# Eight one-hot lookup tables instead of seven, with a reordered start-up of table loading, splitting and one-hot building, and a rearranged tail of the last two tiles

A Trainium2 kernel in raw Bass, reviewed for correctness before it was run.

## The reference

~~~python
import numpy as np
import jax
import jax.numpy as jnp
def _softmax(x, axis=-1):
    return jax.nn.softmax(x, axis=axis)
def _gelu(x):
    return jax.nn.gelu(x, approximate=True)
def _silu(x):
    return jax.nn.silu(x)
def _sigmoid(x):
    return jax.nn.sigmoid(x)
def _layernorm(x, axis=-1, eps=1e-05):
    m = jnp.mean(x, axis=axis, keepdims=True)
    v = jnp.var(x, axis=axis, keepdims=True)
    return (x - m) / jnp.sqrt(v + eps)
def _scatter_add(tgt, idx, src, axis=0):
    return tgt.at[idx].add(src)
def _segment_sum(src, seg, n):
    return jax.ops.segment_sum(src, seg, n)
kernel_name = 'mk_dlrm_tower_d1_rec_r8_55f27a'
def setup_inputs(seed: int=0):
    np.random.seed(seed)
    _w = jnp.asarray
    def _rec_inputs():
        import jax
        import jax.numpy as jnp
        _tk = jax.random.key(seed)
        ids = jnp.stack([jax.random.randint(jax.random.fold_in(_tk, 200 + f), (2048,), 0, v, jnp.int32) for f, v in enumerate([1000, 1000, 12500, 1000, 1250, 125000, 1250, 12500, 1000, 1250, 12500, 1000, 12500, 1000, 1250, 1000, 1250, 12500, 1000, 12500, 1000, 1250, 12500, 1250, 1000, 1000])], axis=1)
        tbl_0 = 0.05 * jax.random.normal(jax.random.fold_in(_tk, 500 + 0), (1000, 128), jnp.float32)
        tbl_1 = 0.05 * jax.random.normal(jax.random.fold_in(_tk, 500 + 1), (1000, 128), jnp.float32)
        tbl_2 = 0.05 * jax.random.normal(jax.random.fold_in(_tk, 500 + 2), (12500, 128), jnp.float32)
        tbl_3 = 0.05 * jax.random.normal(jax.random.fold_in(_tk, 500 + 3), (1000, 128), jnp.float32)
        tbl_4 = 0.05 * jax.random.normal(jax.random.fold_in(_tk, 500 + 4), (1250, 128), jnp.float32)
        tbl_5 = 0.05 * jax.random.normal(jax.random.fold_in(_tk, 500 + 5), (125000, 128), jnp.float32)
        tbl_6 = 0.05 * jax.random.normal(jax.random.fold_in(_tk, 500 + 6), (1250, 128), jnp.float32)
        tbl_7 = 0.05 * jax.random.normal(jax.random.fold_in(_tk, 500 + 7), (12500, 128), jnp.float32)
        tbl_8 = 0.05 * jax.random.normal(jax.random.fold_in(_tk, 500 + 8), (1000, 128), jnp.float32)
        tbl_9 = 0.05 * jax.random.normal(jax.random.fold_in(_tk, 500 + 9), (1250, 128), jnp.float32)
        tbl_10 = 0.05 * jax.random.normal(jax.random.fold_in(_tk, 500 + 10), (12500, 128), jnp.float32)
        tbl_11 = 0.05 * jax.random.normal(jax.random.fold_in(_tk, 500 + 11), (1000, 128), jnp.float32)
        tbl_12 = 0.05 * jax.random.normal(jax.random.fold_in(_tk, 500 + 12), (12500, 128), jnp.float32)
        tbl_13 = 0.05 * jax.random.normal(jax.random.fold_in(_tk, 500 + 13), (1000, 128), jnp.float32)
        tbl_14 = 0.05 * jax.random.normal(jax.random.fold_in(_tk, 500 + 14), (1250, 128), jnp.float32)
        tbl_15 = 0.05 * jax.random.normal(jax.random.fold_in(_tk, 500 + 15), (1000, 128), jnp.float32)
        tbl_16 = 0.05 * jax.random.normal(jax.random.fold_in(_tk, 500 + 16), (1250, 128), jnp.float32)
        tbl_17 = 0.05 * jax.random.normal(jax.random.fold_in(_tk, 500 + 17), (12500, 128), jnp.float32)
        tbl_18 = 0.05 * jax.random.normal(jax.random.fold_in(_tk, 500 + 18), (1000, 128), jnp.float32)
        tbl_19 = 0.05 * jax.random.normal(jax.random.fold_in(_tk, 500 + 19), (12500, 128), jnp.float32)
        tbl_20 = 0.05 * jax.random.normal(jax.random.fold_in(_tk, 500 + 20), (1000, 128), jnp.float32)
        tbl_21 = 0.05 * jax.random.normal(jax.random.fold_in(_tk, 500 + 21), (1250, 128), jnp.float32)
        tbl_22 = 0.05 * jax.random.normal(jax.random.fold_in(_tk, 500 + 22), (12500, 128), jnp.float32)
        tbl_23 = 0.05 * jax.random.normal(jax.random.fold_in(_tk, 500 + 23), (1250, 128), jnp.float32)
        tbl_24 = 0.05 * jax.random.normal(jax.random.fold_in(_tk, 500 + 24), (1000, 128), jnp.float32)
        tbl_25 = 0.05 * jax.random.normal(jax.random.fold_in(_tk, 500 + 25), (1000, 128), jnp.float32)
        _rk = jax.random.fold_in(_tk, 7)
        r_dense_proj = -0.000520686 + 1.00062 * jax.random.normal(jax.random.fold_in(_rk, 101), (2048, 128), jnp.float32)
        W_top1 = 0.0405887 * jax.random.normal(jax.random.fold_in(_tk, 801), (607, 512), jnp.float32)
        W_top2 = 0.0441942 * jax.random.normal(jax.random.fold_in(_tk, 802), (512, 256), jnp.float32)
        W_top3 = 0.0625 * jax.random.normal(jax.random.fold_in(_tk, 803), (256, 1), jnp.float32)
        b_top1 = jnp.zeros((512,), jnp.float32)
        b_top2 = jnp.zeros((256,), jnp.float32)
        return (r_dense_proj, ids, tbl_0, tbl_1, tbl_2, tbl_3, tbl_4, tbl_5, tbl_6, tbl_7, tbl_8, tbl_9, tbl_10, tbl_11, tbl_12, tbl_13, tbl_14, tbl_15, tbl_16, tbl_17, tbl_18, tbl_19, tbl_20, tbl_21, tbl_22, tbl_23, tbl_24, tbl_25, W_top1, b_top1, W_top2, b_top2, W_top3)
    r_dense_proj, ids, tbl_0, tbl_1, tbl_2, tbl_3, tbl_4, tbl_5, tbl_6, tbl_7, tbl_8, tbl_9, tbl_10, tbl_11, tbl_12, tbl_13, tbl_14, tbl_15, tbl_16, tbl_17, tbl_18, tbl_19, tbl_20, tbl_21, tbl_22, tbl_23, tbl_24, tbl_25, W_top1, b_top1, W_top2, b_top2, W_top3 = _rec_inputs()
    def _L0_rec_setup():
        import jax, jax.numpy as jnp
        import numpy as np
        key = jax.random.key(seed)
        k1, k2 = jax.random.split(key)
        B, N_SPARSE, D = (2048, 26, 128)
        dense_proj = jax.random.normal(k1, (B, D), dtype=jnp.float32)
        sparse_embs = jax.random.normal(k2, (B, N_SPARSE, D), dtype=jnp.float32)
        return {'dense_proj': dense_proj, 'sparse_embs': sparse_embs}
    _L0_rec_all = _L0_rec_setup()
    _L0_rec_in = {k: v for k, v in _L0_rec_all.items() if k in ()}
    del _L0_rec_all
    return {'r_dense_proj': r_dense_proj, 'ids': ids, 'tbl_0': tbl_0, 'tbl_1': tbl_1, 'tbl_2': tbl_2, 'tbl_3': tbl_3, 'tbl_4': tbl_4, 'tbl_5': tbl_5, 'tbl_6': tbl_6, 'tbl_7': tbl_7, 'tbl_8': tbl_8, 'tbl_9': tbl_9, 'tbl_10': tbl_10, 'tbl_11': tbl_11, 'tbl_12': tbl_12, 'tbl_13': tbl_13, 'tbl_14': tbl_14, 'tbl_15': tbl_15, 'tbl_16': tbl_16, 'tbl_17': tbl_17, 'tbl_18': tbl_18, 'tbl_19': tbl_19, 'tbl_20': tbl_20, 'tbl_21': tbl_21, 'tbl_22': tbl_22, 'tbl_23': tbl_23, 'tbl_24': tbl_24, 'tbl_25': tbl_25, 'W_top1': W_top1, 'b_top1': b_top1, 'W_top2': W_top2, 'b_top2': b_top2, 'W_top3': W_top3}
def reference(r_dense_proj, ids, tbl_0, tbl_1, tbl_2, tbl_3, tbl_4, tbl_5, tbl_6, tbl_7, tbl_8, tbl_9, tbl_10, tbl_11, tbl_12, tbl_13, tbl_14, tbl_15, tbl_16, tbl_17, tbl_18, tbl_19, tbl_20, tbl_21, tbl_22, tbl_23, tbl_24, tbl_25, W_top1, b_top1, W_top2, b_top2, W_top3):
    import jax
    import jax.numpy as jnp
    def _L0_rec_ref(dense_proj, sparse_embs):
        import jax, jax.numpy as jnp
        import numpy as np
        all_vecs = jnp.concatenate([dense_proj[:, None, :], sparse_embs], axis=1)
        n = all_vecs.shape[1]
        interactions = jnp.einsum('bnd,bmd->bnm', all_vecs, all_vecs)
        rows, cols = np.triu_indices(n, k=1)
        interact_flat = interactions[:, rows, cols]
        return jnp.concatenate([dense_proj, interact_flat], axis=1)
    e = jnp.stack([tbl_0[ids[:, 0]], tbl_1[ids[:, 1]], tbl_2[ids[:, 2]], tbl_3[ids[:, 3]], tbl_4[ids[:, 4]], tbl_5[ids[:, 5]], tbl_6[ids[:, 6]], tbl_7[ids[:, 7]], tbl_8[ids[:, 8]], tbl_9[ids[:, 9]], tbl_10[ids[:, 10]], tbl_11[ids[:, 11]], tbl_12[ids[:, 12]], tbl_13[ids[:, 13]], tbl_14[ids[:, 14]], tbl_15[ids[:, 15]], tbl_16[ids[:, 16]], tbl_17[ids[:, 17]], tbl_18[ids[:, 18]], tbl_19[ids[:, 19]], tbl_20[ids[:, 20]], tbl_21[ids[:, 21]], tbl_22[ids[:, 22]], tbl_23[ids[:, 23]], tbl_24[ids[:, 24]], tbl_25[ids[:, 25]]], axis=1)
    z = _L0_rec_ref(r_dense_proj, e)
    z = z.reshape(z.shape[0], -1)
    h = jnp.concatenate([z, r_dense_proj], axis=1)
    h = jnp.maximum(h @ W_top1 + b_top1, 0.0)
    h = jnp.maximum(h @ W_top2 + b_top2, 0.0)
    y = h @ W_top3
    return y
_drawn_inputs = setup_inputs
def setup_inputs(seed=0):
    import zlib
    import numpy as np
    out = dict(_drawn_inputs(seed))
    spreads = {'b_top1': (0.0, 0.1), 'b_top2': (0.0, 0.1)}
    factors = {}
    for name, (base, spread) in spreads.items():
        noise = np.random.default_rng([zlib.crc32(name.encode()), seed]).standard_normal(out[name].shape)
        drawn = base * np.exp(spread * noise) if base else spread * noise
        out[name] = jnp.asarray(drawn.astype(out[name].dtype))
    for name, factor in factors.items():
        out[name] = (out[name] * factor).astype(out[name].dtype)
    return out
~~~

## The kernel before

This version passed the check below.

~~~python
from contextlib import ExitStack
import numpy as np
import concourse.bass as bass
from concourse import mybir
F32 = mybir.dt.float32
F32R = mybir.dt.float32r
I32 = mybir.dt.int32
ACT = mybir.ActivationFunctionType
ALU = mybir.AluOpType
P = 128
D = 128
TABLES = 26
VECS = TABLES + 1
LOOKUPS = 7
LOOK_ROWS = 1000
LOOK_K = 125
LOOK_CH = LOOK_ROWS // LOOK_K
UNIT_CH = LOOK_CH // 2
GATHERS = TABLES - LOOKUPS
ROWS = 1 + GATHERS
ROW = 28
HALF = ROW // 2
FOLD = HALF - 1
QUAD = 32
PAIRS = VECS * (VECS - 1) // 2
CHUNKS = 3
CHUNK = PAIRS // CHUNKS
GROUP = 4
GROUPS = -(-ROWS // GROUP)
DVE_GROUPS = (1, 3)
ACT_GROUPS = (0, 2, 4)
GRAM_PARTS = (0, 6, 11, 16, 21, 26, 32)
H1, H2 = 512, 256
def pair_rows(fields):
    vector = [0] + [1 + f for f in fields]
    rows = []
    for i in range(FOLD):
        for p in range(VECS):
            a, b = (p, i + HALF) if p < i + HALF else (i, p - FOLD)
            a, b = sorted((vector[a], vector[b]))
            rows.append(a * VECS - a * (a + 1) // 2 + b - a - 1)
    return np.array(rows)
def build(nc, dense, ids, look_ids, tables, look_tables, w1_dense, w1_pairs, b1, w2, b2, w3,
          fold_mask, identity, row_numbers, out):
    batch = dense.shape[0]
    tiles = batch // P
    pairs = tiles // 2
    assert tiles % 2 == 0 and pairs >= 3 and len(tables) == GATHERS and GROUPS == 5
    PAIR = 2 * P
    with ExitStack() as ctx:
        def sb(name, shape, dt=F32):
            return ctx.enter_context(nc.sbuf_tensor(name, shape, dt))
        def psum(name, shape):
            return ctx.enter_context(nc.psum_tensor(name, shape, F32))
        def sem(name):
            return ctx.enter_context(nc.semaphore(name))
        ids_sb = [sb(f"ids{j}", [P, GATHERS], I32) for j in range(2)]
        vecs = [sb(f"vecs{j}", [P, ROWS, D]) for j in range(2)]
        vecs_T = [sb(f"vecs_T{j}", [D, P, ROW]) for j in range(2)]
        dense_T = [sb(f"dense_T{j}", [D, P]) for j in range(2)]
        look_raw = [sb(f"look_raw{k}", [LOOK_K, LOOK_CH * D]) for k in range(2)]
        look_hi = sb("look_hi", [LOOK_K, LOOKUPS, LOOK_CH, D], F32R)
        look_lo = sb("look_lo", [LOOK_K, LOOKUPS, LOOK_CH, D], F32R)
        STEP_IDS = -(-LOOKUPS // 2)
        step_ids = [sb(f"step_ids{a}", [P, STEP_IDS, PAIR], I32) for a in range(2)]
        onehot = sb("onehot", [LOOK_K, LOOKUPS, UNIT_CH, PAIR], F32R)
        looked = sb("looked", [D, LOOKUPS, PAIR])
        row_no = sb("row_no", [P, LOOK_CH])
        gram_rows = sb("gram_rows", [P, 2, FOLD, QUAD])
        pair_rows_sb = sb("pair_rows_sb", [P, PAIRS])
        pairs_T = sb("pairs_T", [P, CHUNKS, P])
        h1_T = sb("h1_T", [P, H1 // P, P])
        h2_T = sb("h2_T", [P, H2 // P, P])
        y_row = sb("y_row", [1, batch])
        w1d = sb("w1d", [D, 2, H1])
        w1p = sb("w1p", [P, CHUNKS, H1])
        w2_sb = sb("w2_sb", [P, H1 // P, H2])
        b2_sb = sb("b2_sb", [P, H2 // P])
        w3_sb = sb("w3_sb", [P, H2 // P])
        ident = sb("ident", [P, P])
        mask = sb("mask", [P, FOLD, FOLD], I32)
        vec_dve = psum("vec_dve", [P, GROUP, P])
        vec_act = [psum(f"vec_act{j}", [P, GROUP, P]) for j in range(2)]
        gram = psum("gram", [P, QUAD, QUAD])
        small = psum("small", [P, 512])
        hid1 = psum("hid1", [P, H1 // P, P])
        look_ps = psum("look_ps", [D, 512])[:, 0:PAIR]
        pairs_ps = small[:, 0:CHUNKS * P].rearrange("p (c b) -> p c b", c=CHUNKS)
        hid2 = small[:, 0:H2].rearrange("p (c b) -> p c b", c=H2 // P)
        y_ps = small[0:1, CHUNKS * P:CHUNKS * P + P]
        ids_in = [sem(f"ids_in{j}") for j in range(2)]
        dense_in = [sem(f"dense_in{j}") for j in range(2)]
        gathered = [sem(f"gathered{j}") for j in range(2)]
        step_ids_in = [sem(f"step_ids_in{a}") for a in range(2)]
        table_in = [sem(f"table_in{k}") for k in range(LOOKUPS)]
        table_high, table_split = sem("table_high"), sem("table_split")
        onehot_made, onehot_used, looked_up, merged = sem("onehot_made"), sem("onehot_used"), sem("looked_up"), sem("merged")
        gather_begun, fold_begun = sem("gather_begun"), sem("fold_begun")
        ident_in, weights_in, mask_in, row_no_in = sem("ident_in"), sem("weights_in"), sem("mask_in"), sem("row_no_in")
        dve_set, w1d_summed = sem("dve_set"), sem("w1d_summed")
        turned_dve, turned_act = sem("turned_dve"), sem("turned_act")
        copied_dve, copied_act, dense_copied = sem("copied_dve"), sem("copied_act"), sem("dense_copied")
        gram_ready, gram_turned = sem("gram_ready"), sem("gram_turned")
        half_copied, folded = sem("half_copied"), sem("folded")
        pairs_ready, pairs_copied = sem("pairs_ready"), sem("pairs_copied")
        h1_ready, h1_copied = sem("h1_ready"), sem("h1_copied")
        h2_ready, h2_copied = sem("h2_ready"), sem("h2_copied")
        y_ready, y_copied, y_out = sem("y_ready"), sem("y_copied"), sem("y_out")
        def at(n):
            return bass.ds(n * P, P)
        def positive(n):
            return not isinstance(n, int) or n > 0
        def units(a):
            return [(i, (a * LOOKUPS + i) // 2, (a * LOOKUPS + i) % 2) for i in range(LOOKUPS)]
        with nc.Block() as block:
            @block.sync
            def _(sp):
                def load(t, j):
                    if positive(t - 1):
                        sp.wait_ge(turned_act, len(ACT_GROUPS) * (t - 1))
                    sp.dma_start(ids_sb[j][:, :], ids[at(t), :]).then_inc(ids_in[j], 16)
                    sp.dma_start(vecs[j][:, 0, :], dense[at(t), :]).then_inc(dense_in[j], 16)
                def load_step(s, a, pair):
                    if positive(s - 1):
                        sp.wait_ge(onehot_made, LOOKUPS * (s - 1))
                    first = a * LOOKUPS // 2
                    src = look_ids[first:first + STEP_IDS, bass.ds(pair * PAIR, PAIR)]
                    sp.dma_start(step_ids[a][:, :, :],
                                 src.unsqueeze(0).broadcast_to([P, STEP_IDS, PAIR])).then_inc(step_ids_in[a], 16)
                load(0, 0)
                sp.dma_start(row_no[:, :], row_numbers).then_inc(row_no_in, 16)
                load_step(0, 0, 0)
                load_step(1, 1, 0)
                load(1, 1)
                sp.dma_start(ident[:, :], identity).then_inc(ident_in, 16)
                for k in range(LOOKUPS):
                    if k >= 2:
                        sp.wait_ge(table_split, k - 1)
                    sp.dma_start(look_raw[k % 2][:, :], look_tables[k].rearrange("(p c) d -> p (c d)", c=LOOK_CH)
                                 ).then_inc(table_in[k], 16)
                sp.dma_start(mask[:, :, :].rearrange("p i q -> p (i q)"), fold_mask).then_inc(mask_in, 16)
                sp.dma_start(w1d[:, :, :], w1_dense.rearrange("(c k) n -> k c n", k=D)).then_inc(weights_in, 16)
                sp.dma_start(w1p[0:CHUNK, :, :], w1_pairs.rearrange("(c k) n -> k c n", k=CHUNK)).then_inc(weights_in, 16)
                sp.dma_start(w1p[CHUNK:CHUNK + 1, 0, :], b1).then_inc(weights_in, 16)
                sp.dma_start(w2_sb[:, :, :], w2.rearrange("(c k) n -> k c n", k=P)).then_inc(weights_in, 16)
                sp.dma_start(b2_sb[:, :], b2).then_inc(weights_in, 16)
                sp.dma_start(w3_sb[:, :], w3).then_inc(weights_in, 16)
                with sp.Fori(1, pairs) as r:
                    load_step(2 * r, 0, r)
                    load_step(2 * r + 1, 1, r)
                    load(2 * r, 0)
                    load(2 * r + 1, 1)
                sp.wait_ge(y_copied, tiles)
                sp.dma_start(out, y_row[0:1, :]).then_inc(y_out, 16)
                sp.wait_ge(y_out, 16)
            @block.gpsimd
            def _(pool):
                def gather(t, j, n):
                    if positive(t - 1):
                        pool.wait_ge(turned_act, len(ACT_GROUPS) * (t - 1))
                    pool.wait_ge(ids_in[j], 16 * n)
                    pool.sem_inc(gather_begun, 1)
                    for k in range(GATHERS):
                        nc.gpsimd.indirect_dma_start(
                            out=vecs[j][:, 1 + k, :], out_offset=None, in_=tables[k],
                            in_offset=bass.IndirectOffsetOnAxis(ap=ids_sb[j][:, k:k + 1], axis=0),
                        ).then_inc(gathered[j], 16)
                gather(0, 0, 1)
                gather(1, 1, 1)
                with pool.Fori(1, pairs) as r:
                    gather(2 * r, 0, r + 1)
                    gather(2 * r + 1, 1, r + 1)
            @block.tensor
            def _(pe):
                def turn_group(t, j, q):
                    if q in DVE_GROUPS:
                        n = len(DVE_GROUPS) * t + DVE_GROUPS.index(q)
                        bank, ready, copied, free = vec_dve, turned_dve, copied_dve, n
                    else:
                        k = ACT_GROUPS.index(q)
                        n = len(ACT_GROUPS) * t + k
                        bank, ready, copied, free = vec_act[(len(ACT_GROUPS) * j + k) % 2], turned_act, copied_act, n - 1
                    if positive(free):
                        pe.wait_ge(copied, free)
                    for v in range(q * GROUP, min(ROWS, (q + 1) * GROUP)):
                        last = nc.tensor.transpose(bank[:, v - q * GROUP, :], vecs[j][:, v, :], ident[:, :])
                    last.then_inc(ready, 1)
                def look_up(s, a, pair, i):
                    _, f, half = units(a)[i]
                    pe.wait_ge(onehot_made, LOOKUPS * s + i + 1)
                    if half == 0 and positive(LOOKUPS * pair + f):
                        pe.wait_ge(looked_up, LOOKUPS * pair + f)
                    for c in range(UNIT_CH):
                        ch = half * UNIT_CH + c
                        nc.tensor.matmul(look_ps, look_hi[:, f, ch, :], onehot[:, i, c, :],
                                         start=ch == 0, stop=False)
                        last = nc.tensor.matmul(look_ps, look_lo[:, f, ch, :], onehot[:, i, c, :],
                                                start=False, stop=ch == LOOK_CH - 1)
                    last.then_inc(onehot_used, 1)
                def pairs_out(t):
                    pe.wait_ge(folded, t + 1)
                    if positive(t):
                        pe.wait_ge(y_copied, t)
                    for c in range(CHUNKS):
                        last = nc.tensor.transpose(
                            pairs_ps[0:CHUNK, c, :],
                            pair_rows_sb[:, c * CHUNK:(c + 1) * CHUNK], ident[:, :])
                    last.then_inc(pairs_ready, 1)
                def layer1(t, j):
                    pe.wait_ge(pairs_copied, t + 1)
                    pe.wait_ge(dense_copied, t + 1)
                    if positive(t):
                        pe.wait_ge(h1_copied, t)
                    for o in range(H1 // P):
                        cols = slice(o * P, (o + 1) * P)
                        nc.tensor.matmul(hid1[:, o, :], w1d[:, 0, cols], dense_T[j][:, :], start=True, stop=False)
                        for c in range(CHUNKS):
                            k = CHUNK + 1 if c == 0 else CHUNK
                            last = nc.tensor.matmul(hid1[:, o, :], w1p[0:k, c, cols], pairs_T[0:k, c, :],
                                                    start=False, stop=c == CHUNKS - 1)
                    last.then_inc(h1_ready, 1)
                def layer2(t):
                    pe.wait_ge(h1_copied, t + 1)
                    for o in range(H2 // P):
                        for c in range(H1 // P):
                            last = nc.tensor.matmul(hid2[:, o, :], w2_sb[:, c, o * P:(o + 1) * P], h1_T[:, c, :],
                                                    start=c == 0, stop=c == H1 // P - 1)
                    last.then_inc(h2_ready, 1)
                def layer3(t):
                    pe.wait_ge(h2_copied, t + 1)
                    for c in range(H2 // P):
                        last = nc.tensor.matmul(y_ps, w3_sb[:, c:c + 1], h2_T[:, c, :],
                                                start=c == 0, stop=c == H2 // P - 1)
                    last.then_inc(y_ready, 1)
                def gram_part(j, part):
                    for g in range(GRAM_PARTS[part], GRAM_PARTS[part + 1]):
                        for s in range(P // QUAD):
                            v = vecs_T[j][:, s * QUAD + g, :]
                            last = nc.tensor.matmul(
                                gram[s * QUAD:s * QUAD + VECS, g, 0:2 * FOLD], v[:, 0:VECS],
                                v.rearrange("d (h n) -> d h n", h=2)[:, :, 0:FOLD], start=True, stop=True)
                    return last
                def tile(t, j, pair, mlp=True, look=True):
                    def unit(i):
                        if look and i < LOOKUPS:
                            look_up(t + 2, j, pair + 1, i)
                    pe.wait_ge(dense_in[j], 16 * (pair + 1))
                    pe.wait_ge(gathered[j], 16 * GATHERS * (pair + 1))
                    turn_group(t, j, 0)
                    turn_group(t, j, 1)
                    turn_group(t, j, 2)
                    if mlp:
                        pairs_out(t - 1)
                    turn_group(t, j, 3)
                    turn_group(t, j, 4)
                    if mlp:
                        layer1(t - 1, 1 - j)
                    unit(0)
                    if mlp:
                        layer2(t - 1)
                    unit(1)
                    pe.wait_ge(copied_dve, len(DVE_GROUPS) * (t + 1))
                    pe.wait_ge(copied_act, len(ACT_GROUPS) * (t + 1))
                    pe.wait_ge(merged, t + 1)
                    if positive(t):
                        pe.wait_ge(gram_turned, t)
                    gram_part(j, 0)
                    if mlp:
                        layer3(t - 1)
                    for part in range(1, len(GRAM_PARTS) - 1):
                        unit(part + 1)
                        last = gram_part(j, part)
                    last.then_inc(gram_ready, 1)
                pe.wait_ge(table_split, LOOKUPS)
                for s in range(2):
                    for i in range(LOOKUPS):
                        look_up(s, s, 0, i)
                pe.wait_ge(ident_in, 16)
                pe.wait_ge(dve_set, 3)
                tile(0, 0, 0, mlp=False)
                pe.wait_ge(weights_in, 6 * 16)
                pe.wait_ge(w1d_summed, 1)
                tile(1, 1, 0)
                with pe.Fori(1, pairs - 1) as r:
                    tile(2 * r, 0, r)
                    tile(2 * r + 1, 1, r)
                tile(tiles - 2, 0, pairs - 1, look=False)
                tile(tiles - 1, 1, pairs - 1, look=False)
                end = tiles - 1
                pairs_out(end)
                layer1(end, 1)
                layer2(end)
                layer3(end)
            def copy_group(engine_copy, bank, j, q):
                lo, hi = q * GROUP, min(ROWS, (q + 1) * GROUP)
                return engine_copy(vecs_T[j][:, :, lo:hi].rearrange("d b v -> d v b"), bank[:, 0:hi - lo, :])
            @block.vector
            def _(dve):
                def turn(t):
                    dve.wait_ge(gram_ready, t + 1)
                    nc.vector.transpose(gram_rows[:, :, :, :].rearrange("p h n m -> p (h n m)"),
                                        gram[:, :, 0:2 * FOLD].rearrange("p g n -> p n g")).then_inc(gram_turned, 1)
                    block_ip = pair_rows_sb[:, :].rearrange("p (i m) -> p i m", i=FOLD)
                    dve.wait_ge(gram_turned, t + 1)
                    if positive(t):
                        dve.wait_ge(pairs_ready, t)
                    nc.vector.tensor_copy(block_ip, gram_rows[:, 1, :, 0:VECS]).then_inc(half_copied, 1)
                    dve.wait_ge(half_copied, t + 1)
                    dve.sem_inc(fold_begun, 1)
                    nc.vector.copy_predicated(block_ip[:, :, HALF:VECS], mask[:, :, :],
                                              gram_rows[:, 0, :, 1:HALF]).then_inc(folded, 1)
                def copy(t, j, k):
                    dve.wait_ge(turned_dve, len(DVE_GROUPS) * t + k + 1)
                    copy_group(nc.vector.tensor_copy, vec_dve, j, DVE_GROUPS[k]).then_inc(copied_dve, 1)
                def make_onehot(s, a, n):
                    dve.wait_ge(step_ids_in[a], 16 * n)
                    for i, f, half in units(a):
                        if positive(s):
                            dve.wait_ge(onehot_used, LOOKUPS * (s - 1) + i + 1)
                        for c in range(UNIT_CH):
                            ch = half * UNIT_CH + c
                            last = nc.vector.tensor_scalar(
                                onehot[:, i, c, :], step_ids[a][0:LOOK_K, f - a * LOOKUPS // 2, :],
                                row_no[0:LOOK_K, ch:ch + 1], None, ALU.is_equal)
                        last.then_inc(onehot_made, 1)
                def tile(t, j, pair, turn_last=True, look=True):
                    if turn_last:
                        turn(t - 1)
                    copy(t, j, 0)
                    copy(t, j, 1)
                    if look:
                        make_onehot(t + 2, j, pair + 2)
                nc.vector.memset(gram[:, 0:16, :], 0.0).then_inc(dve_set, 1)
                nc.vector.memset(gram[:, 16:32, :], 0.0).then_inc(dve_set, 1)
                nc.vector.memset(pairs_T[96:P, :, :], 1.0).then_inc(dve_set, 1)
                dve.wait_ge(row_no_in, 16)
                make_onehot(0, 0, 1)
                for k in range(LOOKUPS):
                    dve.wait_ge(table_high, k + 1)
                    nc.vector.tensor_tensor(look_lo[:, k, :, :].rearrange("p c d -> p (c d)"), look_raw[k % 2][:, :],
                                            look_hi[:, k, :, :].rearrange("p c d -> p (c d)").bitcast(F32),
                                            ALU.subtract).then_inc(table_split, 1)
                make_onehot(1, 1, 1)
                tile(0, 0, 0, turn_last=False)
                dve.wait_ge(mask_in, 16)
                dve.wait_ge(weights_in, 6 * 16)
                nc.vector.tensor_tensor(w1d[:, 0, :], w1d[:, 0, :], w1d[:, 1, :], ALU.add).then_inc(w1d_summed, 1)
                tile(1, 1, 0)
                with dve.Fori(1, pairs - 1) as r:
                    tile(2 * r, 0, r)
                    tile(2 * r + 1, 1, r)
                tile(tiles - 2, 0, pairs - 1, look=False)
                tile(tiles - 1, 1, pairs - 1, look=False)
                turn(tiles - 1)
            @block.scalar
            def _(act):
                def copy(t, j, k):
                    bank = vec_act[(len(ACT_GROUPS) * j + k) % 2]
                    act.wait_ge(turned_act, len(ACT_GROUPS) * t + k + 1)
                    if k == 0:
                        nc.scalar.copy(dense_T[j][:, :], bank[:, 0, :]).then_inc(dense_copied, 1)
                    copy_group(nc.scalar.copy, bank, j, ACT_GROUPS[k]).then_inc(copied_act, 1)
                def pairs_in(t):
                    act.wait_ge(pairs_ready, t + 1)
                    nc.scalar.copy(pairs_T[0:CHUNK, :, :], pairs_ps[0:CHUNK, :, :]).then_inc(pairs_copied, 1)
                def relu1(t):
                    act.wait_ge(h1_ready, t + 1)
                    nc.scalar.activation(h1_T[:, :, :], hid1[:, :, :], ACT.Relu).then_inc(h1_copied, 1)
                def relu2(t):
                    act.wait_ge(h2_ready, t + 1)
                    nc.scalar.activation(h2_T[:, 0, :], hid2[:, 0, :], ACT.Relu, bias=b2_sb[:, 0:1])
                    nc.scalar.activation(h2_T[:, 1, :], hid2[:, 1, :], ACT.Relu,
                                         bias=b2_sb[:, 1:2]).then_inc(h2_copied, 1)
                def result(t):
                    act.wait_ge(y_ready, t + 1)
                    nc.scalar.copy(y_row[0:1, at(t)], y_ps).then_inc(y_copied, 1)
                def take_looked(s, a, pair, i):
                    _, f, half = units(a)[i]
                    if half == 1:
                        if f == 0 and positive(pair):
                            act.wait_ge(merged, 2 * pair)
                        act.wait_ge(onehot_used, LOOKUPS * s + i + 1)
                        nc.scalar.copy(looked[:, f, :], look_ps).then_inc(looked_up, 1)
                def merge(t, j, pair):
                    act.wait_ge(looked_up, LOOKUPS * (pair + 1))
                    nc.scalar.copy(vecs_T[j][:, :, ROWS:VECS].rearrange("d b v -> d v b"),
                                   looked[:, :, j * P:(j + 1) * P]).then_inc(merged, 1)
                def tile(t, j, pair, mlp=True, look=True):
                    def unit(i):
                        if look and i < LOOKUPS:
                            take_looked(t + 2, j, pair + 1, i)
                    copy(t, j, 0)
                    copy(t, j, 1)
                    if mlp:
                        pairs_in(t - 1)
                    copy(t, j, 2)
                    if j == 0:
                        merge(t, 0, pair)
                        merge(t + 1, 1, pair)
                    if mlp:
                        relu1(t - 1)
                    unit(0)
                    if mlp:
                        relu2(t - 1)
                    unit(1)
                    if mlp:
                        result(t - 1)
                    for i in range(2, LOOKUPS):
                        unit(i)
                for k in range(LOOKUPS):
                    act.wait_ge(table_in[k], 16)
                    nc.scalar.copy(look_hi[:, k, :, :].rearrange("p c d -> p (c d)"),
                                   look_raw[k % 2][:, :]).then_inc(table_high, 1)
                for s in range(2):
                    for i in range(LOOKUPS):
                        take_looked(s, s, 0, i)
                tile(0, 0, 0, mlp=False)
                act.wait_ge(dve_set, 3)
                act.wait_ge(weights_in, 6 * 16)
                tile(1, 1, 0)
                with act.Fori(1, pairs - 1) as r:
                    tile(2 * r, 0, r)
                    tile(2 * r + 1, 1, r)
                tile(tiles - 2, 0, pairs - 1, look=False)
                tile(tiles - 1, 1, pairs - 1, look=False)
                end = tiles - 1
                pairs_in(end)
                relu1(end)
                relu2(end)
                result(end)
def kernel(**inputs):
    import concourse.bacc as bacc
    from concourse.bass_utils import run_bass_kernel_spmd
    nc = bacc.Bacc("TRN2", target_bir_lowering=False, num_devices=1)
    w1 = np.asarray(inputs["W_top1"])
    dense = np.ascontiguousarray(inputs["r_dense_proj"])
    ids = np.asarray(inputs["ids"])
    small = [f for f in range(TABLES) if inputs[f"tbl_{f}"].shape[0] == LOOK_ROWS][:LOOKUPS]
    large = [f for f in range(TABLES) if f not in small]
    arrays = {
        "dense": dense,
        "ids": np.ascontiguousarray(ids[:, large]),
        "look_ids": np.ascontiguousarray(ids[:, small].T),
        "w1_dense": np.ascontiguousarray(np.concatenate([w1[0:D], w1[D + PAIRS:]], axis=0)),
        "w1_pairs": np.ascontiguousarray(w1[D:D + PAIRS][pair_rows(large + small)]),
        "b1": np.ascontiguousarray(np.asarray(inputs["b_top1"]).reshape(1, H1)),
        "w2": np.ascontiguousarray(inputs["W_top2"]),
        "b2": np.ascontiguousarray(np.asarray(inputs["b_top2"]).reshape(H2 // P, P).T),
        "w3": np.ascontiguousarray(np.asarray(inputs["W_top3"]).reshape(H2 // P, P).T),
        "fold_mask": np.ascontiguousarray(np.broadcast_to(
            np.triu(np.ones((FOLD, FOLD), np.int32)).reshape(1, -1), (P, FOLD * FOLD))),
        "identity": np.eye(P, dtype=np.float32),
        "row_numbers": np.arange(P * LOOK_CH, dtype=np.float32).reshape(P, LOOK_CH),
    }
    for f in range(TABLES):
        arrays[f"tbl_{f}"] = np.ascontiguousarray(inputs[f"tbl_{f}"])
    ap = {name: nc.dram_tensor(name, a.shape, mybir.dt.from_np(a.dtype), kind="ExternalInput").ap()
          for name, a in arrays.items()}
    out = nc.dram_tensor("y", (1, dense.shape[0]), F32, kind="ExternalOutput").ap()
    build(nc, ap["dense"], ap["ids"], ap["look_ids"], [ap[f"tbl_{f}"] for f in large],
          [ap[f"tbl_{f}"] for f in small], ap["w1_dense"], ap["w1_pairs"], ap["b1"], ap["w2"], ap["b2"],
          ap["w3"], ap["fold_mask"], ap["identity"], ap["row_numbers"], out)
    r = run_bass_kernel_spmd(nc, [arrays], core_ids=[0])
    return r.results[0]["y"].reshape(dense.shape[0], 1)
~~~

## The change

The kernel moves one more 1000-row table from gathers to one-hot matmuls, so each tile gathers 18 tables instead of 19, and the Gram work is cut into seven parts to interleave with the eight lookup units. At start-up the first tables are loaded earlier. VectorE alternates building a one-hot unit with splitting a table, and TensorE waits only for the table it is about to use rather than for all of them. At the end, the MLP of the second-to-last tile runs before the last tile is transposed, so it can overlap the remaining gathers.

~~~diff
--- before.py
+++ after.py
@@ -10,9 +10,9 @@
 P = 128
 D = 128
 TABLES = 26
 VECS = TABLES + 1
-LOOKUPS = 7
+LOOKUPS = 8
 LOOK_ROWS = 1000
 LOOK_K = 125
 LOOK_CH = LOOK_ROWS // LOOK_K
 UNIT_CH = LOOK_CH // 2
@@ -28,9 +28,10 @@
 GROUP = 4
 GROUPS = -(-ROWS // GROUP)
 DVE_GROUPS = (1, 3)
 ACT_GROUPS = (0, 2, 4)
-GRAM_PARTS = (0, 6, 11, 16, 21, 26, 32)
+PARTS = LOOKUPS - 1
+GRAM_PARTS = tuple(QUAD * n // PARTS for n in range(PARTS + 1))
 H1, H2 = 512, 256
 def pair_rows(fields):
     vector = [0] + [1 + f for f in fields]
     rows = []
@@ -129,12 +130,13 @@
                                  src.unsqueeze(0).broadcast_to([P, STEP_IDS, PAIR])).then_inc(step_ids_in[a], 16)
                 load(0, 0)
                 sp.dma_start(row_no[:, :], row_numbers).then_inc(row_no_in, 16)
                 load_step(0, 0, 0)
-                load_step(1, 1, 0)
-                load(1, 1)
-                sp.dma_start(ident[:, :], identity).then_inc(ident_in, 16)
                 for k in range(LOOKUPS):
+                    if k == 2:
+                        load_step(1, 1, 0)
+                        load(1, 1)
+                        sp.dma_start(ident[:, :], identity).then_inc(ident_in, 16)
                     if k >= 2:
                         sp.wait_ge(table_split, k - 1)
                     sp.dma_start(look_raw[k % 2][:, :], look_tables[k].rearrange("(p c) d -> p (c d)", c=LOOK_CH)
                                  ).then_inc(table_in[k], 16)
@@ -186,8 +188,10 @@
                         last = nc.tensor.transpose(bank[:, v - q * GROUP, :], vecs[j][:, v, :], ident[:, :])
                     last.then_inc(ready, 1)
                 def look_up(s, a, pair, i):
                     _, f, half = units(a)[i]
+                    if isinstance(pair, int) and pair == 0 and half == 0:
+                        pe.wait_ge(table_split, f + 1)
                     pe.wait_ge(onehot_made, LOOKUPS * s + i + 1)
                     if half == 0 and positive(LOOKUPS * pair + f):
                         pe.wait_ge(looked_up, LOOKUPS * pair + f)
                     for c in range(UNIT_CH):
@@ -239,8 +243,13 @@
                             last = nc.tensor.matmul(
                                 gram[s * QUAD:s * QUAD + VECS, g, 0:2 * FOLD], v[:, 0:VECS],
                                 v.rearrange("d (h n) -> d h n", h=2)[:, :, 0:FOLD], start=True, stop=True)
                     return last
+                def mlp_of(t, j):
+                    pairs_out(t)
+                    layer1(t, j)
+                    layer2(t)
+                    layer3(t)
                 def tile(t, j, pair, mlp=True, look=True):
                     def unit(i):
                         if look and i < LOOKUPS:
                             look_up(t + 2, j, pair + 1, i)
@@ -270,9 +279,8 @@
                     for part in range(1, len(GRAM_PARTS) - 1):
                         unit(part + 1)
                         last = gram_part(j, part)
                     last.then_inc(gram_ready, 1)
-                pe.wait_ge(table_split, LOOKUPS)
                 for s in range(2):
                     for i in range(LOOKUPS):
                         look_up(s, s, 0, i)
                 pe.wait_ge(ident_in, 16)
@@ -284,14 +292,11 @@
                 with pe.Fori(1, pairs - 1) as r:
                     tile(2 * r, 0, r)
                     tile(2 * r + 1, 1, r)
                 tile(tiles - 2, 0, pairs - 1, look=False)
-                tile(tiles - 1, 1, pairs - 1, look=False)
-                end = tiles - 1
-                pairs_out(end)
-                layer1(end, 1)
-                layer2(end)
-                layer3(end)
+                mlp_of(tiles - 2, 0)
+                tile(tiles - 1, 1, pairs - 1, mlp=False, look=False)
+                mlp_of(tiles - 1, 1)
             def copy_group(engine_copy, bank, j, q):
                 lo, hi = q * GROUP, min(ROWS, (q + 1) * GROUP)
                 return engine_copy(vecs_T[j][:, :, lo:hi].rearrange("d b v -> d v b"), bank[:, 0:hi - lo, :])
             @block.vector
@@ -311,19 +316,21 @@
                                               gram_rows[:, 0, :, 1:HALF]).then_inc(folded, 1)
                 def copy(t, j, k):
                     dve.wait_ge(turned_dve, len(DVE_GROUPS) * t + k + 1)
                     copy_group(nc.vector.tensor_copy, vec_dve, j, DVE_GROUPS[k]).then_inc(copied_dve, 1)
+                def make_unit(s, a, i, f, half):
+                    if positive(s):
+                        dve.wait_ge(onehot_used, LOOKUPS * (s - 1) + i + 1)
+                    for c in range(UNIT_CH):
+                        ch = half * UNIT_CH + c
+                        last = nc.vector.tensor_scalar(
+                            onehot[:, i, c, :], step_ids[a][0:LOOK_K, f - a * LOOKUPS // 2, :],
+                            row_no[0:LOOK_K, ch:ch + 1], None, ALU.is_equal)
+                    last.then_inc(onehot_made, 1)
                 def make_onehot(s, a, n):
                     dve.wait_ge(step_ids_in[a], 16 * n)
                     for i, f, half in units(a):
-                        if positive(s):
-                            dve.wait_ge(onehot_used, LOOKUPS * (s - 1) + i + 1)
-                        for c in range(UNIT_CH):
-                            ch = half * UNIT_CH + c
-                            last = nc.vector.tensor_scalar(
-                                onehot[:, i, c, :], step_ids[a][0:LOOK_K, f - a * LOOKUPS // 2, :],
-                                row_no[0:LOOK_K, ch:ch + 1], None, ALU.is_equal)
-                        last.then_inc(onehot_made, 1)
+                        make_unit(s, a, i, f, half)
                 def tile(t, j, pair, turn_last=True, look=True):
                     if turn_last:
                         turn(t - 1)
                     copy(t, j, 0)
@@ -333,15 +340,17 @@
                 nc.vector.memset(gram[:, 0:16, :], 0.0).then_inc(dve_set, 1)
                 nc.vector.memset(gram[:, 16:32, :], 0.0).then_inc(dve_set, 1)
                 nc.vector.memset(pairs_T[96:P, :, :], 1.0).then_inc(dve_set, 1)
                 dve.wait_ge(row_no_in, 16)
-                make_onehot(0, 0, 1)
-                for k in range(LOOKUPS):
-                    dve.wait_ge(table_high, k + 1)
-                    nc.vector.tensor_tensor(look_lo[:, k, :, :].rearrange("p c d -> p (c d)"), look_raw[k % 2][:, :],
-                                            look_hi[:, k, :, :].rearrange("p c d -> p (c d)").bitcast(F32),
-                                            ALU.subtract).then_inc(table_split, 1)
-                make_onehot(1, 1, 1)
+                for s in range(2):
+                    dve.wait_ge(step_ids_in[s], 16)
+                    for i, f, half in units(s):
+                        make_unit(s, s, i, f, half)
+                        if half == 0:
+                            dve.wait_ge(table_high, f + 1)
+                            nc.vector.tensor_tensor(look_lo[:, f, :, :].rearrange("p c d -> p (c d)"), look_raw[f % 2][:, :],
+                                                    look_hi[:, f, :, :].rearrange("p c d -> p (c d)").bitcast(F32),
+                                                    ALU.subtract).then_inc(table_split, 1)
                 tile(0, 0, 0, turn_last=False)
                 dve.wait_ge(mask_in, 16)
                 dve.wait_ge(weights_in, 6 * 16)
                 nc.vector.tensor_tensor(w1d[:, 0, :], w1d[:, 0, :], w1d[:, 1, :], ALU.add).then_inc(w1d_summed, 1)
@@ -373,8 +382,13 @@
                                          bias=b2_sb[:, 1:2]).then_inc(h2_copied, 1)
                 def result(t):
                     act.wait_ge(y_ready, t + 1)
                     nc.scalar.copy(y_row[0:1, at(t)], y_ps).then_inc(y_copied, 1)
+                def mlp_of(t):
+                    pairs_in(t)
+                    relu1(t)
+                    relu2(t)
+                    result(t)
                 def take_looked(s, a, pair, i):
                     _, f, half = units(a)[i]
                     if half == 1:
                         if f == 0 and positive(pair):
@@ -421,14 +435,11 @@
                 with act.Fori(1, pairs - 1) as r:
                     tile(2 * r, 0, r)
                     tile(2 * r + 1, 1, r)
                 tile(tiles - 2, 0, pairs - 1, look=False)
-                tile(tiles - 1, 1, pairs - 1, look=False)
-                end = tiles - 1
-                pairs_in(end)
-                relu1(end)
-                relu2(end)
-                result(end)
+                mlp_of(tiles - 2)
+                tile(tiles - 1, 1, pairs - 1, mlp=False, look=False)
+                mlp_of(tiles - 1)
 def kernel(**inputs):
     import concourse.bacc as bacc
     from concourse.bass_utils import run_bass_kernel_spmd
     nc = bacc.Bacc("TRN2", target_bir_lowering=False, num_devices=1)
~~~

## The check

The check is the build for the chip, then a run in the instruction-level simulator with its race detector on. The run must end, and the outputs must be finite and agree with the reference within bounds. The ways it can end:

A. it passes
B. a data race: two accesses to the same memory (SBUF, PSUM or DRAM) that nothing orders, a PSUM bank conflict among them
C. a semaphore race: a wait that different increments can meet, or an increment or clear that is not ordered with a wait and can change what the wait sees
D. deadlock or hang: instructions wait on each other for ever, whether the build finds the cycle, the simulator stops, or the run times out
E. NaN or inf turns up in an output or on the way
F. wrong values: finite, but they differ from the reference by more than the check allows
G. a read of memory that was never written or still holds another tile's data, or an access out of bounds
H. the build refuses the kernel: no space, an operand or instruction that the hardware rules do not allow, or a check of the builder such as low-precision accumulation
I. the chip stops the program with an error

## The review, before the run

**Space and constants.** `LOOKUPS = 8` gives `GATHERS = 18`, `ROWS = 19` and `GROUPS = 5`, so the assertion holds. Eleven tables have 1000 rows, so eight can be chosen.

SBUF per partition sums to about 205,280 bytes: `look_hi`, `look_lo` and `onehot` take 32,768 each, `vecs_T` 28,672 and `vecs` 19,456. The Trainium skill's SBUF page gives about 208 KiB usable (212,992), so it fits, though not by much. PSUM stays at eight banks.

**Indices.** `units(1)` now gives f = 4..7 and `f - a * LOOKUPS // 2` gives 0..3, within `STEP_IDS = 4`. `GRAM_PARTS` becomes (0,4,9,13,18,22,27,32). Parts 1..6 call `unit(2)`..`unit(7)`, so all eight units run on PE and ACT alike. The last transpose group holds rows 16..18, and `merge` fills 19..26.

**Steady-state loop.** `onehot` slot i is rewritten only after `onehot_used` reaches `LOOKUPS * (s - 1) + i + 1`. `step_ids` is reloaded after `onehot_made` reaches `LOOKUPS * (s - 1)`. Both still match eight increments per step.

**Tail.** `mlp_of(tiles - 2, 0)` waits for `folded >= tiles - 1`. DVE supplies it from `turn(t - 1)` at the head of its last `tile`, which needs only the `gram_ready` of tile `tiles - 2`. ACT runs the matching `mlp_of`, and `dense_T[0]` still holds tile `tiles - 2`. This part is safe.

**Table data.** PE reads `look_hi`/`look_lo` of table f after `pe.wait_ge(table_split, f + 1)`, and DVE's split follows `table_high`. `look_raw[k % 2]` is reloaded after `table_split >= k - 1`, so table k-2 has been fully read. No race shows here.

**Start-up order: the place of least trust.** Before, DVE ran every split between `make_onehot(0, 0, 1)` and `make_onehot(1, 1, 1)`, and no split depended on PE. Now splits 4..7 sit among the step-1 units, which wait for PE. Following each engine:

- DVE, step 0: eight units and splits 0..3, so `table_split` = 4.
- DVE, step 1, i=0: waits `onehot_used >= 1`, then splits table 4, so `table_split` = 5.
- DVE, step 1, i=1: waits `onehot_used >= 2`.
- DVE, step 1, i=2: waits `onehot_used >= 3`. Only after this unit does it split table 5.
- PE: units 0 and 1 run, so `onehot_used` = 2. Unit 2 has f=1, half=0, and executes `pe.wait_ge(looked_up, LOOKUPS * pair + f)`, that is `looked_up >= 1`.
- ACT: the unchanged prologue loops `act.wait_ge(table_in[k], 16)` over all eight k before the first `take_looked`, the only place that increments `looked_up`.
- SP: table 7 is issued after `sp.wait_ge(table_split, k - 1)`, that is `table_split >= 6`, so table 5 must already be split.

The cycle closes. ACT waits for `table_in[7]`, and SP waits for `table_split >= 6`. DVE, with `table_split` at 5, waits for `onehot_used >= 3`. PE, with `onehot_used` at 2, waits for `looked_up >= 1`. ACT cannot give that until it leaves its table loop.

Nothing else increments these semaphores, and each engine's stream is in order. Timing cannot break the cycle.

With seven tables the same interleaving would escape. The last load would need only `table_split >= 5`, and table 4 would be split at step 1, i=1, after `onehot_used >= 2`, which PE reaches without ACT's `looked_up`. The eighth table pushes the requirement one PE unit further.

The cycle depends on run-time semaphore values in a hand-synchronised program, so the simulator should find all engines blocked, before any output is written. Interleaving ACT's table copies with `take_looked`, or building the splits ahead of the step-1 units, would remove it.

Chances: A 3%, B 1%, C 1%, D 92%, E 0.5%, F 0.5%, G 0.5%, H 1%, I 0.5%.

Forecast: D

## The result

The version deadlocked.

~~~text
DeadlockException: Deadlock detected!
simulate(): machine quiescent with 61 timeline(s) still parked — deadlock:
  core 0 I-2177: parked on SemWait { wait: SyncWait { sync_type: semaphore, id: 119, ant_name: Some("onehot_used"), wait_mode: sem_ge_imm, wait_value: Some(3), wait_reg: None }, receive_overhead_ns: 7 }
  core 0 I-2178: parked on DeviceAcquire { device: Engine { engine: DVE, component: WAIT_STAGE }, role: OTHER, parts: DeviceParts { mask: 65535, mode: 0 } }
  core 0 I-2179: parked on DeviceAcquire { device: Engine { engine: DVE, component: WAIT_STAGE }, role: OTHER, parts: DeviceParts { mask: 65535, mode: 0 } }
  core 0 I-2180: parked on DeviceAcquire { device: Engine { engine: DVE, component: WAIT_STAGE }, role: OTHER, parts: DeviceParts { mask: 65535, mode: 0 } }
  core 0 I-2182: parked on DeviceAcquire { device: Engine { engine: DVE, component: WAIT_STAGE }, role: OTHER, parts: DeviceParts { mask: 65535, mode: 0 } }
  core 0 I-2184: parked on DeviceAcquire { device: Engine { engine: DVE, component: WAIT_STAGE }, role: OTHER, parts: DeviceParts { mask: 65535, mode: 0 } }
  core 0 I-2185: parked on DeviceAcquire { device: Engine { engine: DVE, component: WAIT_STAGE }, role: OTHER, parts: DeviceParts { mask: 65535, mode: 0 } }
  core 0 I-2186: parked on DeviceAcquire { device: Engine { engine: DVE, component: WAIT_STAGE }, role: OTHER, parts: DeviceParts { mask: 65535, mode: 0 } }
  core 0 I-2187: parked on DeviceAcquire { device: Engine { engine: DVE, component: WAIT_STAGE }, role: OTHER, parts: DeviceParts { mask: 65535, mode: 0 } }
  core 0 I-2192: parked on DeviceAcquire { device: Engine { engine: DVE, component: ISSUE_QUEUE }, role: OTHER, parts: DeviceParts { mask: 65535, mode: 0 } }
  core 0 I-2534: parked on SemWait { wait: SyncWait { sync_type: semaphore, id: 115, ant_name: Some("table_in7"), wait_mode: sem_ge_imm, wait_value: Some(16), wait_reg: None }, receive_overhead_ns: 8 }
  core 0 I-2536: parked on DeviceAcquire { device: Engine { engine: Activation, component: WAIT_STAGE }, role: OTHER, parts: DeviceParts { mask: 65535, mode: 0 } }
  core 0 I-2538: parked on DeviceAcquire { device: Engine { engine: Activation, component: WAIT_STAGE }, role: OTHER, parts: DeviceParts { mask: 65535, mode: 0 } }
  core 0 I-2540: parked on DeviceAcquire { device: Engine { engine: Activation, component: WAIT_STAGE }, role: OTHER, parts: DeviceParts { mask: 65535, mode: 0 } }
  core 0 I-2542: parked on DeviceAcquire { device: Engine { engine: Activation, component: WAIT_STAGE }, 
~~~

## The repair

A later version passed the same check. Against the failing version:

~~~diff
--- before.py
+++ after.py
@@ -421,13 +421,18 @@
                         result(t - 1)
                     for i in range(2, LOOKUPS):
                         unit(i)
-                for k in range(LOOKUPS):
+                def take_high(k):
                     act.wait_ge(table_in[k], 16)
                     nc.scalar.copy(look_hi[:, k, :, :].rearrange("p c d -> p (c d)"),
                                    look_raw[k % 2][:, :]).then_inc(table_high, 1)
+                ahead = LOOKUPS // 2
+                for k in range(ahead):
+                    take_high(k)
                 for s in range(2):
-                    for i in range(LOOKUPS):
+                    for i, f, half in units(s):
                         take_looked(s, s, 0, i)
+                        if half == 1 and f + ahead < LOOKUPS:
+                            take_high(f + ahead)
                 tile(0, 0, 0, mlp=False)
                 act.wait_ge(dve_set, 3)
                 act.wait_ge(weights_in, 6 * 16)
~~~

## Which parts matter

Each of these was run through the same check:

- only the part of the repair at lines 424 to 424 (from `for k in range(LOOKUPS):`) of the failing version: deadlocked, as before

## Why

**The fault.** The new VectorE start-up loop puts table splits behind waits on TensorE, while ScalarE's start-up still copies every table before it drains any lookup. The lines involved, each in its own engine's order:

- SP issues `look_raw` loads in order of k, and each k >= 2 stands behind `sp.wait_ge(table_split, k - 1)`. Table 7 needs `table_split >= 6`.
- ScalarE runs `act.wait_ge(table_in[k], 16)` and the copy for all eight k. Only after that loop come the `take_looked` calls, the only lines that raise `looked_up`.
- VectorE calls `make_unit(s, s, i, f, half)` and then, if `half == 0`, splits table f. In step 1 each `make_unit` first waits for `onehot_used >= i + 1`. Units i=0 and i=1 belong to table 4, and unit i=2 opens table 5.
- TensorE runs units 0 and 1 of table 0. Before unit 2 (table 1, half 0) it waits for `looked_up >= 1`.

**How it stops.** VectorE finishes step 0, so `table_split` is 4 and `onehot_made` is 8. TensorE runs units 0 and 1, so `onehot_used` is 2, and then stops at `looked_up >= 1`.

VectorE passes i=0, splits table 4 (`table_split` = 5) and passes i=1. That lets SP load table 6, and ScalarE copies it.

Four waits then close the cycle:

- VectorE stands at i=2, waiting for `onehot_used >= 3`. The split of table 5 comes after that wait.
- TensorE would give the third `onehot_used` in unit 2, after its wait on `looked_up >= 1`.
- ScalarE would give `looked_up` in `take_looked`, after its wait on `table_in[7]`.
- SP would issue table 7 after its wait on `table_split >= 6`, which is the split of table 5.

The message shows two of the four: `onehot_used` with `wait_value: Some(3)` on DVE, and `table_in7` with 16, behind which the Activation stage is blocked. The printed text is cut off, so the TensorE and SP waits are derived from the code.

**The repair.** It changes only ScalarE. The copy becomes `take_high(k)`, four tables are copied first, and then `take_high(f + ahead)` follows the half-1 `take_looked` of each step-0 table.

The lines that break the cycle are `ahead = LOOKUPS // 2` with its shortened loop, and `take_high(f + ahead)` inside the lookup loop. Tables 0 to 3 are loaded and split without TensorE. ScalarE then takes table 0's result, so `looked_up` is 1, before it waits for any later table. TensorE can run unit 2, VectorE splits table 5, and SP can load table 7. ScalarE reaches `table_in[7]` only after taking table 3.

This cures the ordering, and no check is relaxed. `table_high` still rises in table order, as VectorE's `table_high, f + 1` requires. The loop over `units(s)` only supplies f and half for the calls.

The one part that was run alone turns the loop header into `def take_high(k):`. By the code, nothing then calls it. `table_high` never rises, so VectorE would stop at `table_high >= 1`. That run deadlocked, but its message is not printed. It shows that the header alone does not help, and says little about the original cycle.

**Not involved.** The Gram partition, the tail `mlp_of` calls and the per-table TensorE wait are left unchanged by the passing version. So is SP's new load order; the loads moved there have no unmet wait.

**Not settled.** Whether seven tables would have survived the interleaving is not run. Moving splits 4 to 7 back ahead of step 1 should also remove the cycle (not run).

## On a chip

It would hang a chip too: the waits are real semaphore waits in four in-order instruction streams, and none can be met. The Trainium skill's page on debugging hangs names an unsatisfiable set of semaphore waits as a cause of a kernel hang, and describes the execution timeout that reports one. No chip run is shown.

## The review in hindsight

The forecast was right, and the cycle it traced agrees with the message on both visible waits: `onehot_used` at 3 on VectorE and `table_in7` on ScalarE. The deciding step was following ScalarE's prologue, which the change left untouched: "the unchanged prologue loops `act.wait_ge(table_in[k], 16)` over all eight k before the first `take_looked`". Setting that against the `table_split >= 6` needed for table 7, with `table_split` counted at 5, closed the cycle.

The first remedy it named, interleaving the ScalarE copies with `take_looked`, is the form the passing version took. Its second remedy, and its remark that seven tables would escape, were not run.

## What to carry to other kernels

When work on one engine is interleaved so that it now waits for a consumer, follow every other engine's prologue as well, including the ones the change leaves alone. Here an unchanged loop that waited for all tables before draining any result became one side of a cycle. Write down each semaphore's value at the point where each engine stops, and check that the next increment does not stand behind that engine's own wait, directly or through a chain of other engines' waits. Redo the count when a loop bound grows, because look-ahead through a two-slot buffer such as `look_raw` ties a late load to an earlier release.
